# Attention sweep of the second GNN layer: variance sum of squares split between GpSimd and VectorE, leaky-ReLU cut into pieces inside the VectorE chain, and an adjusted ScalarE order

A Trainium2 kernel in raw Bass, reviewed for correctness before it was run.

## The reference

~~~python
import numpy as np
import jax
import jax.numpy as jnp
def _softmax(x, axis=-1):
    return jax.nn.softmax(x, axis=axis)
def _gelu(x):
    return jax.nn.gelu(x, approximate=True)
def _silu(x):
    return jax.nn.silu(x)
def _sigmoid(x):
    return jax.nn.sigmoid(x)
def _layernorm(x, axis=-1, eps=1e-05):
    m = jnp.mean(x, axis=axis, keepdims=True)
    v = jnp.var(x, axis=axis, keepdims=True)
    return (x - m) / jnp.sqrt(v + eps)
def _scatter_add(tgt, idx, src, axis=0):
    return tgt.at[idx].add(src)
def _segment_sum(src, seg, n):
    return jax.ops.segment_sum(src, seg, n)
kernel_name = 'mk_gnn_resnorm_d4_gnn_r16_9fa0d0'
def setup_inputs(seed: int=0):
    np.random.seed(seed)
    _w = jnp.asarray
    def _rec_inputs():
        import jax
        import jax.numpy as jnp
        _gk = jax.random.key(seed)
        x = -0.0005121 + 1.001 * jax.random.normal(jax.random.fold_in(_gk, 1), (6250, 64), jnp.float32)
        _s = jax.random.randint(jax.random.fold_in(_gk, 2), (100000,), 0, 6250, jnp.int32)
        _d = jax.random.randint(jax.random.fold_in(_gk, 3), (100000,), 0, 6250, jnp.int32)
        _loop = jnp.arange(6250, dtype=jnp.int32)
        src = jnp.concatenate([_s, _d, _loop])
        dst = jnp.concatenate([_d, _s, _loop])
        _o = jnp.argsort(dst, stable=True)
        src = src[_o]
        dst = dst[_o]
        edge_attr_64 = 0.000189758 + 1.00013 * jax.random.normal(jax.random.fold_in(_gk, 12), (206250, 64), jnp.float32)
        return (x, src, dst, edge_attr_64)
    x, src, dst, edge_attr_64 = _rec_inputs()
    def _L0_gnn_setup():
        import jax, jax.numpy as jnp
        import numpy as np
        N_NODES = 3125
        N_EDGES = 50000
        IN_F = 64
        OUT_F = 64
        BN_EPS = 1e-05
        key = jax.random.key(seed)
        k1, k2, k3 = jax.random.split(key, 3)
        x = jax.random.normal(k1, (N_NODES, IN_F), dtype=jnp.float32)
        edge_index = jax.random.randint(k2, (2, N_EDGES), 0, N_NODES, dtype=jnp.int64)
        W = jax.random.normal(k3, (IN_F, OUT_F), dtype=jnp.float32) * (1.0 / np.sqrt(IN_F))
        b = jnp.zeros((OUT_F,), dtype=jnp.float32)
        gamma = jnp.ones((OUT_F,), dtype=jnp.float32)
        beta = jnp.zeros((OUT_F,), dtype=jnp.float32)
        return {'x': x, 'edge_index': edge_index, 'W': W, 'b': b, 'gamma': gamma, 'beta': beta}
    _L0_gnn_all = _L0_gnn_setup()
    _L0_gnn_in = {k: v for k, v in _L0_gnn_all.items() if k in ('W', 'b', 'gamma', 'beta')}
    del _L0_gnn_all
    def _L1_gnn_setup():
        import jax, jax.numpy as jnp
        import numpy as np
        N, E, D, H = (6250, 50000, 64, 4)
        O = D
        def _ln(x, g, b, eps=1e-05):
            m = x.mean(-1, keepdims=True)
            v = ((x - m) ** 2).mean(-1, keepdims=True)
            return (x - m) * jax.lax.rsqrt(v + eps) * g + b
        def _leaky(x):
            return jnp.where(x >= 0, x, 0.01 * x)
        key = jax.random.key(seed)
        ks = jax.random.split(key, 12)
        def xavier(k, shape):
            lim = np.sqrt(6.0 / (shape[-2] + shape[-1]))
            return jax.random.uniform(k, shape, jnp.float32, -lim, lim)
        return {'x': jax.random.normal(ks[0], (N, D), jnp.float32), 'edge_index': jax.random.randint(ks[1], (2, E), 0, N, jnp.int32), 'edge_feature': jax.random.normal(ks[2], (E, D), jnp.float32), 'Kv2v': xavier(ks[3], (H, D, O)), 'Ke2v': xavier(ks[4], (H, D, O)), 'Vv2v': xavier(ks[5], (H, D, O)), 'Ve2v': xavier(ks[6], (H, D, O)), 'Wu': xavier(ks[7], (H, 2 * O, 2 * O)), 'bu': jnp.zeros((H, 2 * O), jnp.float32), 'ln_g': jnp.ones((H, 2 * O), jnp.float32), 'ln_b': jnp.zeros((H, 2 * O), jnp.float32), 'Wm': xavier(ks[8], (H, 2 * O, O)), 'bm': jnp.zeros((H, O), jnp.float32), 'mln_g': jnp.ones((H, O), jnp.float32), 'mln_b': jnp.zeros((H, O), jnp.float32), 'Wc': xavier(ks[9], (H * O, O)), 'bc': jnp.zeros((O,), jnp.float32), 'bn_g': jnp.ones((O,), jnp.float32), 'bn_b': jnp.zeros((O,), jnp.float32)}
    _L1_gnn_all = _L1_gnn_setup()
    _L1_gnn_in = {k: v for k, v in _L1_gnn_all.items() if k in ('Kv2v', 'Ke2v', 'Vv2v', 'Ve2v', 'Wu', 'bu', 'ln_g', 'ln_b', 'Wm', 'bm', 'mln_g', 'mln_b', 'Wc', 'bc', 'bn_g', 'bn_b')}
    del _L1_gnn_all
    def _L2_gnn_setup():
        import jax, jax.numpy as jnp
        import numpy as np
        N_NODES = 3125
        N_EDGES = 50000
        D_FEAT = 64
        key = jax.random.key(seed)
        k_x, k_e, k_w = jax.random.split(key, 3)
        x = jax.random.normal(k_x, (N_NODES, D_FEAT), dtype=jnp.float32)
        edge_index = jax.random.randint(k_e, (2, N_EDGES), 0, N_NODES, dtype=jnp.int64)
        W = jax.random.normal(k_w, (D_FEAT, D_FEAT), dtype=jnp.float32) / np.sqrt(D_FEAT)
        b = jnp.zeros((D_FEAT,), dtype=jnp.float32)
        return {'x': x, 'edge_index': edge_index, 'W': W, 'b': b}
    _L2_gnn_all = _L2_gnn_setup()
    _L2_gnn_in = {k: v for k, v in _L2_gnn_all.items() if k in ('W', 'b')}
    del _L2_gnn_all
    def _L3_gnn_setup():
        import jax, jax.numpy as jnp
        import numpy as np
        EPS = 1e-12
        def _l2_normalize(x):
            n = jnp.linalg.norm(x, axis=-1, keepdims=True)
            return x / jnp.maximum(n, EPS)
        key = jax.random.key(seed)
        k1, k2, k3 = jax.random.split(key, 3)
        N, E, D = (6250, 75000, 64)
        feat = jax.random.normal(k1, (N, D), dtype=jnp.float32)
        beta = jnp.ones((1,), dtype=jnp.float32)
        src = jax.random.randint(k2, (E,), 0, N, dtype=jnp.int32)
        dst = jax.random.randint(k3, (E,), 0, N, dtype=jnp.int32)
        return {'feat': feat, 'beta': beta, 'src': src, 'dst': dst}
    _L3_gnn_all = _L3_gnn_setup()
    _L3_gnn_in = {k: v for k, v in _L3_gnn_all.items() if k in ('beta',)}
    del _L3_gnn_all
    return {'x': x, 'src': src, 'dst': dst, 'edge_attr_64': edge_attr_64, 'L0_gnn_W': _L0_gnn_in['W'], 'L0_gnn_b': _L0_gnn_in['b'], 'L0_gnn_gamma': _L0_gnn_in['gamma'], 'L0_gnn_beta': _L0_gnn_in['beta'], 'L1_gnn_Kv2v': _L1_gnn_in['Kv2v'], 'L1_gnn_Ke2v': _L1_gnn_in['Ke2v'], 'L1_gnn_Vv2v': _L1_gnn_in['Vv2v'], 'L1_gnn_Ve2v': _L1_gnn_in['Ve2v'], 'L1_gnn_Wu': _L1_gnn_in['Wu'], 'L1_gnn_bu': _L1_gnn_in['bu'], 'L1_gnn_ln_g': _L1_gnn_in['ln_g'], 'L1_gnn_ln_b': _L1_gnn_in['ln_b'], 'L1_gnn_Wm': _L1_gnn_in['Wm'], 'L1_gnn_bm': _L1_gnn_in['bm'], 'L1_gnn_mln_g': _L1_gnn_in['mln_g'], 'L1_gnn_mln_b': _L1_gnn_in['mln_b'], 'L1_gnn_Wc': _L1_gnn_in['Wc'], 'L1_gnn_bc': _L1_gnn_in['bc'], 'L1_gnn_bn_g': _L1_gnn_in['bn_g'], 'L1_gnn_bn_b': _L1_gnn_in['bn_b'], 'L2_gnn_W': _L2_gnn_in['W'], 'L2_gnn_b': _L2_gnn_in['b'], 'L3_gnn_beta': _L3_gnn_in['beta']}
def reference(x, src, dst, edge_attr_64, L0_gnn_W, L0_gnn_b, L0_gnn_gamma, L0_gnn_beta, L1_gnn_Kv2v, L1_gnn_Ke2v, L1_gnn_Vv2v, L1_gnn_Ve2v, L1_gnn_Wu, L1_gnn_bu, L1_gnn_ln_g, L1_gnn_ln_b, L1_gnn_Wm, L1_gnn_bm, L1_gnn_mln_g, L1_gnn_mln_b, L1_gnn_Wc, L1_gnn_bc, L1_gnn_bn_g, L1_gnn_bn_b, L2_gnn_W, L2_gnn_b, L3_gnn_beta):
    import jax
    import jax.numpy as jnp
    def _L0_gnn_ref(x, edge_index, W, b, gamma, beta):
        import jax, jax.numpy as jnp
        import numpy as np
        N_NODES = 3125
        N_EDGES = 50000
        IN_F = 64
        OUT_F = 64
        BN_EPS = 1e-05
        N = x.shape[0]
        loop = jnp.arange(N, dtype=edge_index.dtype)
        src = jnp.concatenate([edge_index[0], loop])
        dst = jnp.concatenate([edge_index[1], loop])
        deg = jnp.zeros((N,), dtype=x.dtype).at[dst].add(1.0)
        dinv = jnp.where(deg > 0, jax.lax.rsqrt(deg), 0.0)
        norm = dinv[src] * dinv[dst]
        h = x @ W
        msg = h[src] * norm[:, None]
        out = jax.ops.segment_sum(msg, dst, num_segments=N) + b
        mean = jnp.mean(out, axis=0)
        var = jnp.mean((out - mean) ** 2, axis=0)
        out = (out - mean) * jax.lax.rsqrt(var + BN_EPS) * gamma + beta
        return jax.nn.relu(out)
    def _L1_gnn_ref(x, edge_index, edge_feature, Kv2v, Ke2v, Vv2v, Ve2v, Wu, bu, ln_g, ln_b, Wm, bm, mln_g, mln_b, Wc, bc, bn_g, bn_b):
        import jax, jax.numpy as jnp
        import numpy as np
        N, E, D, H = (6250, 50000, 64, 4)
        O = D
        def _ln(x, g, b, eps=1e-05):
            m = x.mean(-1, keepdims=True)
            v = ((x - m) ** 2).mean(-1, keepdims=True)
            return (x - m) * jax.lax.rsqrt(v + eps) * g + b
        def _leaky(x):
            return jnp.where(x >= 0, x, 0.01 * x)
        src, dst = (edge_index[0], edge_index[1])
        n = x.shape[0]
        scale = 1.0 / np.sqrt(2.0 * O).astype(np.float32)
        heads = []
        for h in range(Kv2v.shape[0]):
            K_v = x @ Kv2v[h]
            V_v = x @ Vv2v[h]
            K_E = edge_feature @ Ke2v[h]
            V_E = edge_feature @ Ve2v[h]
            q_i = K_v[dst]
            alpha = jnp.concatenate([q_i * K_v[src], q_i * K_E], axis=1) * scale
            gate = jax.nn.sigmoid(_ln(alpha, ln_g[h], ln_b[h]))
            m = jnp.concatenate([V_v[src], V_E], axis=1)
            m = (m @ Wu[h] + bu[h]) * gate
            m = _leaky(_ln(m @ Wm[h] + bm[h], mln_g[h], mln_b[h]))
            heads.append(jax.ops.segment_sum(m, dst, num_segments=n))
        hv = jnp.concatenate(heads, axis=1)
        out = hv @ Wc + bc
        mu = out.mean(0)
        var = ((out - mu) ** 2).mean(0)
        out = (out - mu) * jax.lax.rsqrt(var + 1e-05) * bn_g + bn_b
        return _leaky(out) + x
    def _L2_gnn_ref(x, edge_index, W, b):
        import jax, jax.numpy as jnp
        import numpy as np
        N_NODES = 3125
        N_EDGES = 50000
        D_FEAT = 64
        src = edge_index[0]
        dst = edge_index[1]
        n_nodes = x.shape[0]
        x_j = x[src]
        msg = jax.nn.relu(jnp.einsum('ed,df->ef', x_j, W) + b)
        out = jax.ops.segment_sum(msg, dst, num_segments=n_nodes)
        return out
    def _L3_gnn_ref(feat, beta, src, dst):
        import jax, jax.numpy as jnp
        import numpy as np
        EPS = 1e-12
        def _l2_normalize(x):
            n = jnp.linalg.norm(x, axis=-1, keepdims=True)
            return x / jnp.maximum(n, EPS)
        N = feat.shape[0]
        nh = _l2_normalize(feat)
        e = beta[0] * jnp.sum(nh[src] * nh[dst], axis=-1)
        emax = jax.ops.segment_max(e, dst, num_segments=N)
        emax = jnp.where(jnp.isfinite(emax), emax, 0.0)
        p = jnp.exp(e - emax[dst])
        psum = jax.ops.segment_sum(p, dst, num_segments=N)
        p = p / jnp.maximum(psum[dst], EPS)
        msg = feat[src] * p[:, None]
        out = jax.ops.segment_sum(msg, dst, num_segments=N)
        return out
    edge_index = jnp.stack([src, dst])
    x = _layernorm(x + _L0_gnn_ref(x, edge_index, L0_gnn_W, L0_gnn_b, L0_gnn_gamma, L0_gnn_beta), axis=-1)
    x = _layernorm(x + _L1_gnn_ref(x, edge_index, edge_attr_64, L1_gnn_Kv2v, L1_gnn_Ke2v, L1_gnn_Vv2v, L1_gnn_Ve2v, L1_gnn_Wu, L1_gnn_bu, L1_gnn_ln_g, L1_gnn_ln_b, L1_gnn_Wm, L1_gnn_bm, L1_gnn_mln_g, L1_gnn_mln_b, L1_gnn_Wc, L1_gnn_bc, L1_gnn_bn_g, L1_gnn_bn_b), axis=-1)
    x = _layernorm(x + _L2_gnn_ref(x, edge_index, L2_gnn_W, L2_gnn_b), axis=-1)
    x = _layernorm(x + _L3_gnn_ref(x, L3_gnn_beta, src, dst), axis=-1)
    return x
_drawn_inputs = setup_inputs
def setup_inputs(seed=0):
    import zlib
    import numpy as np
    out = dict(_drawn_inputs(seed))
    spreads = {'L0_gnn_b': (0.0, 0.8),
     'L0_gnn_gamma': (1.0, 0.2),
     'L0_gnn_beta': (0.0, 0.1),
     'L1_gnn_bu': (0.0, 0.311),
     'L1_gnn_ln_g': (1.0, 0.6),
     'L1_gnn_ln_b': (0.0, 0.737),
     'L1_gnn_bm': (0.0, 0.1),
     'L1_gnn_mln_g': (1.0, 0.2),
     'L1_gnn_mln_b': (0.0, 0.342),
     'L1_gnn_bc': (0.0, 0.8),
     'L1_gnn_bn_g': (1.0, 0.2),
     'L1_gnn_bn_b': (0.0, 0.1),
     'L2_gnn_b': (0.0, 0.1)}
    factors = {}
    for name, (base, spread) in spreads.items():
        noise = np.random.default_rng([zlib.crc32(name.encode()), seed]).standard_normal(out[name].shape)
        drawn = base * np.exp(spread * noise) if base else spread * noise
        out[name] = jnp.asarray(drawn.astype(out[name].dtype))
    for name, factor in factors.items():
        out[name] = (out[name] * factor).astype(out[name].dtype)
    return out
~~~

## The kernel before

This version passed the check below.

Parts that the change does not touch are left out, as marked.

~~~python
from contextlib import ExitStack
import concourse.bass as bass
from concourse import mybir
F32 = mybir.dt.float32
BF16 = mybir.dt.bfloat16
I32 = mybir.dt.int32
ALU = mybir.AluOpType
ACT = mybir.ActivationFunctionType
AX = mybir.AxisListType.X
DVE = mybir.EngineType.DVE
PE = mybir.EngineType.PE
ACTE = mybir.EngineType.Activation
SPE = mybir.EngineType.SP
P = 128
N = 6250
E = 206250
D = 64
H = 4
G = 4
U = 4
T = -(-E // (P * U * G)) * U * G
NG = T // G
NBK = NG // U
NC = -(-N // P)
NP = NC * P
WIN = P
NW = NP + G * WIN
RUN = 256
RUNS = T * P // RUN
EDGES = NC + 1
PART = 10
NB = 7
BC = NC // NB
ROW1 = D + H * D
PAIR = D + 2 * H * D
SUM3 = D + 1
EPS = 1e-5
EPS1 = 128 * EPS
EPS_NORM = 1e-12
NBLK = -(-NP // 512)
TC = [min(P, T - i) for i in range(0, T, P)]
S = 8
R = T // S
SU = 4
KEY = 13
DUP = 256.0
DD = 7
CH_N = 392
GRP = 4 * CH_N
HALF = 2 * GRP
SLOTS = 4
NU = -(-NC // 2)
W_N = 448
WIDE = 2 * W_N
NQ = NP // WIDE
ASLOTS = 4
XB = 4
BIG = 1.0e30
ARENA = 26112
MAGIC = float(0x5F3759DF)
# ... lines 61 to 73 left out
def gnn(nc, a, out):
    ctx = ExitStack()
    with ctx:
        def sb(name, shape, dt=F32):
            return ctx.enter_context(nc.sbuf_tensor(name, shape, dt))
        def sem(name):
            return ctx.enter_context(nc.semaphore(name))
        def dram(name, shape, dt=F32):
            return nc.dram_tensor(name, shape, dt, kind="Internal").ap()
# ... lines 83 to 227 left out
        psum = ctx.enter_context(nc.psum_tensor("psum", [P, 8, 512], F32))
# ... lines 229 to 281 left out
        kv_in = [sem(f"kv_in{s}") for s in range(U)]
        keys_in = [sem(f"keys_in{s}") for s in range(U)]
        hot_in = [sem(f"hot_in{s}") for s in range(2)]
        hot_kept = [sem(f"hot_kept{s}") for s in range(2)]
        edge0_in = [sem(f"edge0_in{s}") for s in range(2)]
        keys0_done = sem("keys0_done")
        keys0_out = sem("keys0_out")
        keys_kept = [sem(f"keys_kept{s}") for s in range(2)]
        xn_in = sem("xn_in")
        ea_in = [sem(f"ea_in{s}") for s in range(U)]
        products = sem("products")
        row_in = sem("dst_row_in")
        near_in = [sem(f"near_in{z}") for z in range(2)]
        hot_turned = sem("hot_turned")
        q_done = sem("q_done")
        q_out = sem("q_out")
        stats1 = sem("stats1")
        chain1 = sem("chain1")
        normed = sem("normed")
        alpha_t = sem("alpha_t")
        gated = sem("gated")
        xt_turned = sem("xt_turned")
        xt_ready = sem("xt_ready")
        m_done = sem("m_done")
        gm_ready = sem("gm_ready")
        o_done = sem("o_done")
        o_taken = sem("o_taken")
        chain2 = sem("chain2")
        sums1 = sem("sums1")
        added1 = sem("added1")
        y_affine = sem("y_affine")
        msg_ready = sem("msg_ready")
        CH = 15
        C2 = 1
        block = ctx.enter_context(nc.Block())
        loads = [
            (dst_t[:, :], a["dst_t"]),
            (base_b, a["dst_t"][0:1, :].to_broadcast([P, T])), (fm, a["x_t"]),
            (src_t[:, :], a["src_t"]),
            (xn, a["x"].rearrange("(p c) d -> p c d", c=NC)),
            (w0[:, :], a["w0"]), (w2[:, :], a["w2"]), (kv[:, :], a["kv"]),
            (ke[D:P, :], a["ke"]), (wu[:, :, :], a["wu"]), (wm[:, :, :], a["wm"]),
            (wc[:, :, :], a["wc"]), (cols[:, :, :], a["cols"]), (vecs[:, :], a["vecs"]),
            (bm_row[:, :, :], a["bm"]), (mg[:, :], a["mg"].to_broadcast([P, H * D])),
            (mb[:, :], a["mb"].to_broadcast([P, H * D])), (b2[:, :], a["b2"].to_broadcast([P, D])),
            (beta3[:, :], a["beta3"].to_broadcast([P, 1])),
        ]
        ALL_IN = 16 * len(loads)
        marks, vcount = {}, [0]
        act_order = ["deg", "bn0", "relu0", "ln0"] + [f"fm{i}" for i in range(NBLK)] + \
                    ["bn1", "ln1", "ln2", "nrm", "ln3"]
        act_number = {name: i + 1 for i, name in enumerate(act_order)}
        pe_number, at = {}, 0
        for name, count in [("fuse", 1), ("table0", NB), ("self0", NBLK), ("key_turn", len(TC)), ("fold0", 2), ("y0_n", NB), ("x1_f", NB), ("table1", NB),
                            ("wc", NBLK), ("y1_n", NB), ("x2_f", NB), ("table2", NB), ("y2_n", NB),
# ... lines 337 to 367 left out
        def _(dve):
            V = nc.vector
# ... lines 370 to 379 left out
            def rows_norm(dst, src, spare, name):
                total, mean = small[:, 0:NC], dn[:, :]
                link(V.tensor_reduce(total, src, AX, ALU.add))
                link(V.tensor_scalar(mean, total, 1.0 / D, None, ALU.mult))
                link(V.tensor_tensor(src, src, wide(mean), ALU.subtract))
                link(V.tensor_tensor(spare, src, src, ALU.mult))
                link(V.tensor_reduce(total, spare, AX, ALU.add))
                link(V.tensor_scalar(total, total, 1.0 / D, EPS, ALU.mult, ALU.add), mark=name)
                act_done(name)
# ... lines 389 to 404 left out
            def evict(name, *ops):
                for b in range(NB):
                    dve.wait_ge(pe_batch, pe_number[name, b])
                    for op in ops:
                        link(op(slice(b * BC, (b + 1) * BC), node_ps[b % 2]), mark=f"{name}{b}")
            def spaced(ps, n):
                return ps[:, 0:BC * P].rearrange("p (c d) -> p c d", c=BC)[:, :, 0:n]
            def one_hot(dst, g):
# ... lines 413 to 500 left out
            def hot(g, k, s):
                after(dve, hot_kept[s % 2], 16 * (2 * k + s // 2))
                one_hot(hot_out[s % 2], g).then_inc(hot_made, 1)
            def put(r, k, s, inside):
                z = s % 2
                last = DD * r
# ... lines 507 to 512 left out
                dve.wait_ge(dedup, last + 2)
                V.tensor_reduce(degs[:, :], same, AX, ALU.add).then_inc(dedup, 1)
                after(dve, reused, r - 2)
                dve.wait_ge(dedup, last + 3)
# ... lines 517 to 538 left out
            def add_heads(at_, mark):
                for j, head in enumerate(stream_heads(DVE)):
                    own = at_[:, bass.ds(head, 1)]
                    link(V.tensor_tensor(own, own, at_[:, N + 1 + j:N + 2 + j], ALU.add), mark=mark)
            take_halves(dense0, both)
            add_heads(both, "heads0")
            for half in range(2):
                dve.wait_ge(pe_batch, pe_number["fold0", half])
                own = acc[0:D, 0, half * HALF:(half + 1) * HALF].rearrange("p (i n) -> p i n", n=CH_N)
                link(V.tensor_tensor(own, own, psum[0:D, :, 0:CH_N], ALU.add), mark=f"fold0{half}")
            link(V.tensor_tensor(fm, acc[0:D, 0, 0:NP], dinv_cols, ALU.mult))
            link(V.tensor_scalar(fm, fm, vecs[:, 0:1], None, ALU.add))
            bn_vectors("bn0", vecs[:, 1:2], vecs[:, 2:3], fm)
            evict("y0_n", lambda c, ps: V.tensor_tensor(xa[:, c, :], spaced(ps, D), xn[:, c, :], ALU.add))
            rows_norm(xn, xa, xb, "ln0")
            evict("x1_f", lambda c, ps: V.tensor_copy(fm_c[:, c, :], spaced(ps[0:D], P)))
            for b in range(NB):
                dve.wait_ge(pe_batch, pe_number["table1", b])
# ... lines 557 to 569 left out
            for s in range(2):
                link(V.memset(o_sq[s], P * EPS), mark="sweep1")
            Q = G * H
            def halves(p):
                return p.rearrange("p t (a n) -> p t a n", a=2)
            def product(g, k, s):
                dve.wait_ge(kv_in[s], 64 * (k + 1))
                dve.wait_ge(keys_in[s], 16 * (k + 1))
                dve.wait_ge(q_out, 2 * (g + 1))
                V.tensor_tensor(halves(pair[s][:, :, D:PAIR]), halves(pair[s][:, :, D:PAIR]),
                                q.unsqueeze(2).to_broadcast([P, G, 2, H * D]), ALU.mult).then_inc(products, 1)
            def turn_hot(g):
# ... lines 582 to 584 left out
                                ALU.is_equal).then_inc(hot_turned, 1)
            def sweep1(i, k, s, inside):
                now = [inside or 0 <= i - lag < NG for lag in range(5)]
                z, odd = s % 2, (s + 1) % 2
                def stats(t):
                    for h in range(H):
                        V.bn_stats(st[:, t * H + h, :], halves(pair[s][:, :, D:PAIR])[:, t, :, h * D:(h + 1) * D]
                                   ).then_inc(stats1, 1)
                def gate_m(h):
                    dve.wait_ge(m_done, H * (i - 1) + h + 1)
                    dve.wait_ge(gated, H * (i - 1) + h + 1)
                    V.scalar_tensor_tensor(gm[odd][:, h, :, :].rearrange("p t n -> p (t n)"),
                                           psum[:, 4 + h % 2, :], cols[:, 0, h:h + 1],
                                           gate[:, h % 2, :], ALU.add, ALU.mult).then_inc(gm_ready, 1)
                if now[0]:
                    after(dve, chain1, i * CH)
                    dve.wait_ge(products, i + 1)
                    stats(0)
                    stats(1)
                if now[1]:
                    after(dve, o_done, 2 * (i - 2))
                    gate_m(0)
                if now[0]:
                    stats(2)
                    stats(3)
                if now[1]:
                    gate_m(1)
                if now[4]:
                    dve.wait_ge(y_affine, 2 * (i - 3))
                    V.scalar_tensor_tensor(y[z], y[z], 0.01, y[z], ALU.mult, ALU.max).then_inc(msg_ready, 1)
                n = [0]
                def small_step(ins):
                    ins.then_inc(chain1, 1)
                    n[0] += 1
                def settle():
                    dve.wait_ge(chain1, i * CH + n[0])
                if now[0]:
                    dve.wait_ge(stats1, Q * (i + 1))
                if now[3]:
                    dve.wait_ge(o_taken, 2 * (i - 2))
                root = rstd[z]
                if now[2]:
                    dve.wait_ge(normed, Q * (i - 1))
                small_step(V.tensor_tensor(d2, st[:, :, 1], st[:, :, 4], ALU.subtract))
                small_step(V.tensor_tensor(sm, st[:, :, 1], st[:, :, 4], ALU.add))
                small_step(V.scalar_tensor_tensor(m2, st[:, :, 2], P * EPS1, st[:, :, 5], ALU.add, ALU.add))
                small_step(V.tensor_reduce(var[:, Q:2 * Q], o_sq[odd], AX, ALU.add))
                settle()
                small_step(V.scalar_tensor_tensor(d2, d2, P / 4.0, d2, ALU.mult, ALU.mult))
                settle()
                small_step(V.tensor_tensor(var[:, 0:Q], d2, m2, ALU.add))
                settle()
                small_step(V.tensor_scalar(root.bitcast(I32), var.bitcast(I32), -0.5, MAGIC, ALU.mult, ALU.add))
                settle()
                small_step(V.scalar_tensor_tensor(u, root, 1.0, root, ALU.mult, ALU.mult))
                settle()
                small_step(V.tensor_tensor(u, u, var, ALU.mult))
                settle()
                small_step(V.scalar_tensor_tensor(u, u, -10.0 / 3.0, u, ALU.add, ALU.mult))
                settle()
                small_step(V.scalar_tensor_tensor(root, u, 5.0, root, ALU.add, ALU.mult))
                settle()
                small_step(V.scalar_tensor_tensor(u, root, -0.5 * 0.375 ** 3 * P ** 0.5, root, ALU.mult, ALU.mult))
                settle()
                small_step(V.tensor_tensor(u, u, var, ALU.mult))
                settle()
                small_step(V.scalar_tensor_tensor(root, u, 1.5 * 0.375 * P ** 0.5, root, ALU.add, ALU.mult))
                settle()
                small_step(V.scalar_tensor_tensor(shift[z], sm, -0.5, root[:, 0:Q], ALU.mult, ALU.mult))
                assert n[0] == CH
                if now[1]:
                    gate_m(2)
                    gate_m(3)
                if inside or i + 1 < NG:
                    product(i + 1, k + (s + 1) // U, (s + 1) % U)
                if inside or i + 2 < NG:
                    turn_hot(i + 2)
                if now[3]:
                    after(dve, sums1, 2 * (i - 4))
                    V.tensor_tensor(y[odd], o_sb[odd], root[:, Q:2 * Q].unsqueeze(2).to_broadcast([P, Q, D]),
                                    ALU.mult).then_inc(chain2, 1)
            turn_hot(0)
            product(0, 0, 0)
            turn_hot(1)
            steps(dve, sweep1, NG, 8, 4, spare=U)
            dve.wait_ge(added1, 3 * NG)
            act_done(f"fm{NBLK - 1}")
            dve.wait_ge(xn_in, 16)
            scale, shift_ = bn_vectors("bn1", vecs[:, 4:5], vecs[:, 5:6], fm)
            link(V.tensor_scalar(fm, fm, scale, shift_, ALU.mult, ALU.add))
            link(V.scalar_tensor_tensor(fm, fm, 0.01, fm, ALU.mult, ALU.max), mark="y1_f")
            evict("y1_n", lambda c, ps: V.tensor_tensor(xa[:, c, :], spaced(ps, D), xn[:, c, :], ALU.add))
            link(V.tensor_tensor(xa, xa, xn, ALU.add))
            rows_norm(xn, xa, xb, "ln1")
            evict("x2_f", lambda c, ps: V.tensor_copy(fm_c[:, c, :], spaced(ps[0:D], P)))
            evict("table2", lambda c, ps: V.tensor_tensor(
                xa[:, c, :], ps[:, 0:BC * D].rearrange("p (c d) -> p c d", c=BC),
                b2[:, :].unsqueeze(1).to_broadcast([P, BC, D]), ALU.add))
            link(V.tensor_scalar(xa, xa, 0.0, None, ALU.max), mark="t2")
            take_halves(dense2, acc[:, 0, 0:NP])
            add_heads(acc[:, 0, 0:NP], "heads2")
            evict("y2_n", lambda c, ps: V.tensor_tensor(xa[:, c, :], spaced(ps, D), xn[:, c, :], ALU.add))
            rows_norm(xn, xa, xb, "ln2")
            link(V.tensor_tensor(xb, xn, xn, ALU.mult))
            link(V.tensor_reduce(small[:, 0:NC], xb, AX, ALU.add), mark="nrm")
            act_done("nrm")
            link(V.tensor_scalar(small[:, 0:NC], small[:, 0:NC], EPS_NORM, None, ALU.max))
            link(V.reciprocal(dn[:, :], small[:, 0:NC]))
            for side in range(2):
                link(V.tensor_tensor(nh_two[:, :, side, :], xn, wide(dn[:, :]), ALU.mult), mark="nh")
            link(V.tensor_scalar(gap_b[:, :], beta3[:, :], -1.0, None, ALU.mult))
            link(V.tensor_tensor(gap_b[:, :], gap_b[:, :], beta3[:, :], ALU.max))
            link(V.tensor_scalar(gap_b[:, :], gap_b[:, :], -4.0, -4.0, ALU.mult, ALU.add))
            link(V.tensor_scalar(far_i[:, :], ident[:, :], gap_b[:, 0:1], None, ALU.mult))
# ... lines 699 to 712 left out
            for n in range(NU * NQ):
# ... lines 714 to 716 left out
                after(dve, m_peak, n - 6)
                own = acc[:, 0:z, col * WIDE:(col + 1) * WIDE].rearrange("p a (i n) -> p a i n", i=2)
                V.tensor_tensor(own, own, psum[:, 4 * b:4 * b + 4, 0:W_N].rearrange("p (i a) n -> p a i n", a=2)[:, 0:z],
                                ALU.max).then_inc(m_peak, 1)
            dve.wait_ge(m_peak, NU * NQ)
            link(V.tensor_tensor(peak, peak, acc[:, 1, 0:NP], ALU.max))
            for j, head in enumerate(heads):
                at_ = peak[:, bass.ds(head, 1)]
                link(V.tensor_tensor(at_, at_, peak[:, N + 1 + j:N + 2 + j], ALU.max))
            for j, head in enumerate(heads):
                link(V.tensor_copy(peak[:, N + 1 + j:N + 2 + j], peak[:, bass.ds(head, 1)]), mark="peak")
# ... lines 728 to 748 left out
            def add_weights(n):
# ... lines 750 to 754 left out
                if u == 0:
                    after(dve, x_merged, w)
                    V.tensor_copy(own, new).then_inc(x_den, 1)
                else:
                    dve.wait_ge(x_den, n - 1)
                    V.tensor_tensor(own, own, new, ALU.add).then_inc(x_den, 1)
                if u == NU - 1 and i == 1:
                    dve.wait_ge(x_den, n + 1)
# ... lines 763 to 785 left out
        def _(act):
            A = nc.scalar
# ... lines 788 to 806 left out
            for r in range(2):
                A.dma_start(key_rows[r], key_runs[r:r + 1].to_broadcast([P, S, P])).then_inc(rows_in[r], 16)
            def keys_out(g, k, s, inside):
                z = s % 2
                after(act, keys_kept[z], 16 * (2 * k + s // 2))
# ... lines 812 to 817 left out
            dve_done("bn0_vec")
            A.activation(fm, fm, ACT.Relu, bias=small[0:D, 56:57], scale=small[0:D, 54:55]).then_inc(act_step, 1)
            root("ln0", small[:, 0:NC])
            dve_done("sweep1")
            def take_q(g, j):
                act.wait_ge(q_done, 2 * g + j + 1)
                after(act, products, g)
                A.activation(q[:, 2 * j:2 * j + 2, :].rearrange("p t n -> p (t n)"), psum[:, 7, :],
                             ACT.Copy).then_inc(q_out, 1)
            def sweep1(i, k, s, inside):
                now = [inside or 0 <= i - lag < NG for lag in range(6)]
                z, odd = s % 2, (s + 1) % 2
                if inside and s == 0:
                    held[:] = group_bases(ACTE, i - 5, U)
                if now[5] and not inside:
                    held[s:s + 1] = group_bases(ACTE, i - 5, 1)
                def take_sums():
                    act.wait_ge(sums1, 2 * (i - 4))
                    after(act, added1, 3 * (i - 5))
                    for half in range(2):
                        own = acc[:, half, bass.ds(held[s], 1)]
                        A.activation(own, psum[:, half, 0:1], ACT.Identity, bias=own).then_inc(added1, 1)
                    A.activation(acc[:, :, 1:NW][:, :, bass.ds(held[s], G * WIN - 1)], psum[:, 0:2, 1:G * WIN],
                                 ACT.Copy).then_inc(added1, 1)
                def norm(g, slot, z, h):
                    after(act, alpha_t, H * g + h - 1)
                    for t in range(G):
                        at_ = pair[slot][:, t, D:PAIR].rearrange("p (a n) -> p a n", a=2)[:, :, h * D:(h + 1) * D]
                        to = normal[h % 2][:, t, :].rearrange("p (a d) -> p a d", a=2)
                        n = t * H + h
                        A.activation(to, at_, ACT.Identity, bias=shift[z][:, n:n + 1],
                                     scale=rstd[z][:, n:n + 1]).then_inc(normed, 1)
                def sigmoid(h):
                    act.wait_ge(alpha_t, H * (i - 1) + h + 1)
                    after(act, gm_ready, H * (i - 1) + h - 1)
                    A.activation(gate[:, h % 2, :], psum[:, 2 + h % 2, :], ACT.Sigmoid,
                                 bias=cols[:, 2, h:h + 1], scale=cols[:, 1, h:h + 1]).then_inc(gated, 1)
                def take_o(j):
                    act.wait_ge(o_done, 2 * (i - 2) + j + 1)
                    pair = slice(2 * j * H, 2 * (j + 1) * H)
                    ps = psum[:, 6, :].rearrange("p (q d) -> p q d", d=D)
                    A.activation(o_sq[z][:, pair, 0:D], ps, ACT.Square, scale=(P / D) ** 0.5)
                    A.activation(o_sb[z][:, pair, :], ps, ACT.Copy).then_inc(o_taken, 1)
                if now[1]:
                    sigmoid(0)
                    sigmoid(1)
                if now[0]:
                    act.wait_ge(xt_turned, i + 1)
                    after(act, m_done, H * (i - 3))
                    A.activation(xt[s][0:D].rearrange("p t n -> p (t n)"), psum[0:D, 7, :],
                                 ACT.Copy).then_inc(xt_ready, 1)
                if now[1]:
                    norm(i - 1, (s + 3) % U, odd, 2)
                if now[5]:
                    take_sums()
                if now[1]:
                    norm(i - 1, (s + 3) % U, odd, 3)
                if inside or i + 1 < NG:
                    take_q(i + 1, 0)
                if now[1]:
                    sigmoid(2)
                if now[2]:
                    after(act, chain2, C2 * (i - 3))
                    take_o(0)
                if inside or i + 1 < NG:
                    take_q(i + 1, 1)
                if now[1]:
                    sigmoid(3)
                if now[0]:
                    act.wait_ge(chain1, CH * (i + 1))
                    norm(i, s, z, 0)
                    norm(i, s, z, 1)
                if now[2]:
                    take_o(1)
            held = [None] * U
            for j in range(2):
                take_q(0, j)
            steps(act, sweep1, NG, 8, 5, spare=U)
            for i in range(NBLK):
                act.wait_ge(pe_batch, pe_number["wc", i])
                n = min(512, NP - 512 * i)
                A.activation(fm[:, 512 * i:512 * i + n], psum[0:D, i % 4, 0:n], ACT.Identity,
                             bias=vecs[:, 3:4]).then_inc(act_step, 1)
            root("bn1", small[0:D, 51:52])
            root("ln1", small[:, 0:NC])
            root("ln2", small[:, 0:NC])
            root("nrm", small[:, 0:NC])
            dve_done("sweep3")
            for n in range(NU * NQ):
# ... lines 907 to 909 left out
                A.activation(far_w[n % 2][:, 0:z, :], blk_a[n % ASLOTS][:, 0:z, :], ACT.Relu, bias=one_col[:, 0:1],
                             scale=-1.0).then_inc(m_far, 1)
            def take(w):
                act.wait_ge(x_sums, 4 * (w + 1))
# ... lines 914 to 927 left out
        def _(pe):
            M = nc.tensor
# ... lines 930 to 938 left out
            def to_nodes(src, n):
                return lambda c, ps, j: M.transpose(ps[:, j * P:j * P + n], src[0:n, c, :], ident[0:n, 0:n])
            def to_features(src):
                return lambda c, ps, j: M.transpose(ps[0:D, j * P:(j + 1) * P], src[:, c, :], ident[:, :])
            def times(w, n):
                return lambda c, ps, j: M.matmul(ps[:, j * n:(j + 1) * n], fm_c[:, c, :], w, start=True, stop=True)
            pe.wait_ge(s_load, ALL_IN)
            pe.wait_ge(s_vload, 32)
# ... lines 947 to 958 left out
            for c, n in enumerate(TC):
                if c >= 4:
                    dve_done(f"key_turn{c - 4}")
                M.transpose(psum[0:n, 4 + c % 4, 0:P], key_t[:, c * P:c * P + n], ident[:, :]).then_inc(pe_batch, 1)
            def keys(g, k, s, inside):
                z = s % 2
                pe.wait_ge(edge0_in[z], 16 * (2 * k + s // 2 + 1))
# ... lines 966 to 974 left out
            def dense(d):
                for half in range(2):
                    for u in range(NU):
                        for piece in range(2):
# ... lines 979 to 993 left out
                            else:
                                pe.wait_ge(d.sums, 16 * half + 8 * (u - NU + 2) + 4 * (piece + 1))
                                pe.sem_inc(d.used, 1)
            dense(dense0)
# ... lines 998 to 1012 left out
            def expand(g, at_z, count, j):
# ... lines 1014 to 1022 left out
                last.then_inc(q_done, 1)
            def sweep1(i, k, s, inside):
                now = [inside or 0 <= i - lag < NG for lag in range(5)]
                z, odd = s % 2, (s + 1) % 2
# ... lines 1027 to 1045 left out
                def m_u(h):
                    pe.wait_ge(xt_ready, i)
                    pe.wait_ge(ea_in[prev], 16 * ((i - 1) // U + 1) if isinstance(i, int) else 16 * (k + (s + 3) // U))
                    after(pe, gm_ready, H * (i - 1) + h - 1)
                    M.matmul(psum[:, 4 + h % 2, :], wvu[:, h, :], xt[prev].rearrange("p t n -> p (t n)"),
# ... lines 1051 to 1066 left out
                def sums(j):
                    pe.wait_ge(hot_in[z], 16 * (2 * (k - 1) + s // 2 + 1))
                    pe.wait_ge(msg_ready, i - 3)
                    for t in (2 * j, 2 * j + 1):
                        for half in range(2):
# ... lines 1072 to 1122 left out
            dve_done("heads2")
            def folded(c, ps, j):
                return M.matmul(ps[:, j * P:j * P + D], acc_c[:, c, :], fold[:, :], start=True, stop=True)
            def folded_den(c, ps, j):
                folded(c, ps, j)
                return M.matmul(ps[:, j * P + D:j * P + SUM3], den_c[:, c, :], one_col[:, :], start=True, stop=True)
# ... lines 1129 to 1159 left out
            def scores(n):
# ... lines 1161 to 1167 left out
                last.then_inc(x_dots, 1)
            def weigh(n):
                m, i = n // 2, n % 2
                u, w = m % NU, m // NU
# ... lines 1172 to 1188 left out
            for n in range(2 * NU * NQ):
                if n + 2 < 2 * NU * NQ:
                    scores(n + 2)
                weigh(n)
            dve_done("den3")
            dve_done("heads3")
            node_pass("y3_n", folded_den)
        @block.gpsimd
        def _(pool):
            K = nc.gpsimd
# ... lines 1199 to 1201 left out
            K.iota(trash[:, :], [[NP, S]], base=N * NP, channel_multiplier=1).then_inc(s_iota, 1)
            pool.wait_ge(s_load, ALL_IN)
            dst_runs = a["dst_l"].rearrange("p t -> (p t)").rearrange("(r n) -> r n", n=RUN)
            for c in range(EDGES):
                if c % PART == 0:
                    pool.wait_ge(dve_step, marks[f"run{c // PART}"])
                K.indirect_dma_start(out=runs_i[:, c, :], out_offset=None, in_=dst_runs,
                                     in_offset=bass.IndirectOffsetOnAxis(ap=run_idx[:, c:c + 1], axis=0)
                                     ).then_inc(run_in[c // PART], 16)
            def gather(dst, table, idx, landed):
                pool.sem_inc(gather_go, 1)
                for t in range(G):
                    K.indirect_dma_start(out=dst[:, t, :], out_offset=None, in_=table,
                                         in_offset=bass.IndirectOffsetOnAxis(ap=idx[:, t:t + 1], axis=0)
                                         ).then_inc(landed, 16)
            def next_block(blk, r, landed, copied):
                for s in range(U):
                    after(pool, landed[s], 64 * (blk - 1))
                K.tensor_copy(idx_blk[r][:, :], src_t[:, bass.ds(blk * U * G, U * G)]).then_inc(copied, 1)
            def blocks(body, landed, copied, first=1):
                def pair_of(kk, inside):
                    for r in range(2):
                        blk = 2 * kk + r
                        pool.wait_ge(copied, blk + 1)
                        for s in range(U):
                            if s == U // 2 and (inside or blk + 1 < NBK):
                                next_block(blk + 1, (r + 1) % 2, landed, copied)
                            body(blk * U + s, s, idx_blk[r][:, s * G:(s + 1) * G])
                        if not inside and blk + 1 == NBK:
                            break
                next_block(0, 0, landed, copied)
                for kk in range(first):
                    pair_of(kk, False)
                with pool.Fori(first, NBK // 2) as kk:
                    pair_of(kk, True)
                pair_of(NBK // 2, False)
            def put(r, k, s, inside):
                pool.wait_ge(cells_ready, r + 1)
                for j in range(S):
                    q = j // (S // 2)
                    if j % (S // 2) == 0:
                        after(pool, put_done[q], 16 * (S // 2) * r)
                        pool.sem_inc(put_go, 1)
                    K.indirect_dma_start(out=adj, out_offset=bass.IndirectOffsetOnAxis(ap=put_idx[s][:, j:j + 1], axis=0),
                                         in_=put_val[s][:, j:j + 1], in_offset=None, compute_op=ALU.add
                                         ).then_inc(put_done[q], 16)
                pool.sem_inc(reused, 1)
            pool.wait_ge(filled, 16 * (2 * NC + 1))
            steps(pool, put, R, SU, u=SU, spare=2)
            pool.wait_ge(dve_step, marks["sweep1"])
            def affine(g, z):
                y4 = y[z].rearrange("p (t h) d -> p t (h d)", t=G)
                pool.wait_ge(chain2, C2 * (g + 1))
                K.tensor_tensor(y4, y4, mg[:, :].unsqueeze(1).to_broadcast([P, G, H * D]),
                                ALU.mult).then_inc(y_affine, 1)
                pool.wait_ge(y_affine, 2 * g + 1)
                K.tensor_tensor(y4, y4, mb[:, :].unsqueeze(1).to_broadcast([P, G, H * D]),
                                ALU.add).then_inc(y_affine, 1)
            Q = G * H
            def sweep1(g, s, idx):
                z = s % 2
                after(pool, normed, Q * (g - 3))
                after(pool, xt_turned, g - 3)
                gather(pair[s][:, :, 0:ROW1], table1, idx, kv_in[s])
                if not isinstance(g, int) or g >= 5:
                    affine(g - 5, 1 - z)
            blocks(sweep1, kv_in, idx_ready, 2)
            for g in range(NG, NG + 5):
                affine(g - 5, (g - 5) % 2)
        @block.sync
        def _(sp):
            def dve_done(mark):
                sp.wait_ge(dve_step, marks[mark])
            for dst, src in loads:
                sp.dma_start(dst, src).then_inc(s_load, 16)
            dve_done("v_zero")
            sp.dma_start(v_blocks[0:D, :, 0:D], a["vv_t"]).then_inc(s_vload, 16)
            sp.dma_start(v_blocks[D:P, :, D:P], a["ve_t"]).then_inc(s_vload, 16)
            adj_rows = adj.rearrange("(p c n) o -> p c (n o)", p=P, c=NC)
            dve_done("zeros")
            for c in range(NC):
                for half in range(2):
                    sp.dma_start(adj_rows[:, c, half * HALF:(half + 1) * HALF], zeros).then_inc(filled, 16)
            sp.dma_start(table1q[NP:NP + WIN, :], zeros[:, 0:H * D]).then_inc(filled, 16)
            dve_done("deg")
            def whole_group(kept, g):
                if isinstance(g, int):
                    return kept[g, :, :]
                return kept[bass.ds(g, 1), :, :].rearrange("o p n -> (o p) n")
            def keep(g, k, s, inside):
                z = s % 2
                after(sp, keys0_done, 2 * (g - 1))
                sp.dma_start(edge0[z].rearrange("p t n -> p (t n)"), a["edge_t"][:, bass.ds(g * G * P, G * P)]
                             ).then_inc(edge0_in[z], 16)
                if inside or g >= 1:
                    send(g - 1, 1 - z)
            def send(g, z):
# ... lines 1299 to 1302 left out
                sp.dma_start(whole_group(kept_keys, g), keys0[z]).then_inc(keys_kept[z], 16)
            def key_tiles(r, k, s, inside):
                if inside or r >= 2:
                    sp.wait_ge(dedup, DD * (r - 2) + 1)
                    sp.dma_start(key_rows[s % 2], key_runs[bass.ds(r, 1)].to_broadcast([P, S, P])
                                 ).then_inc(rows_in[s % 2], 16)
                keep(2 * r, 2 * k + s // 2, 2 * (s % 2), inside)
                keep(2 * r + 1, 2 * k + s // 2, 2 * (s % 2) + 1, True)
            steps(sp, key_tiles, R, SU, u=SU, spare=2)
# ... lines 1312 to 1314 left out
            def blocks_in(d):
                for half in range(2):
                    for u in range(NU):
                        for piece in range(2):
                            n = (half * NU + u) * 2 + piece
                            after(sp, d.used, n - SLOTS + 1)
                            at_ = half * HALF + piece * GRP
                            sp.dma_start(blk[n % SLOTS][:, 0:len(sides(u)), :], pair_rows(u, slice(at_, at_ + GRP))
                                         ).then_inc(d.blk_in[n % SLOTS], 16)
# ... lines 1324 to 1338 left out
            Q = G * H
            def edges(g, k, s, inside):
                if inside or g >= 6:
                    z = s % 2
                    after(sp, sums1, 2 * (g - 7))
                    sp.dma_start(onehot[z].rearrange("p t w -> p (t w)"), whole_group(kept_hot, g - 6)
                                 ).then_inc(hot_in[z], 16)
                if inside or g < NG:
                    after(sp, normed, Q * (g - 3))
                    sp.dma_start(pair[s][:, :, ROW1:PAIR], whole_group(kept_keys, g).rearrange("p (t n) -> p t n", t=G)
# ... lines 1349 to 1394 left out
def kernel(**inputs):
# ... lines 1396 to 1427 left out
    aps = {n: nc.dram_tensor("in_" + n, v.shape, mybir.dt.from_np(v.dtype), kind="ExternalInput").ap()
           for n, v in arrays.items()}
    out = nc.dram_tensor("out", (N, D), F32, kind="ExternalOutput").ap()
# ... lines 1431 to 1434 left out
~~~

## The change

The change takes work off VectorE's critical path in the first edge sweep. GpSimd now adds the upper half of each row of squares onto the lower half, so VectorE reduces 33 columns instead of 65, with the epsilon column moved to index 0. The leaky-ReLU is cut into eight pieces that fill the gaps between the dependent small steps of the reciprocal-root chain. ScalarE also takes the first half of the next group's q out of PSUM one norm earlier, so that bank 7 comes free sooner.

~~~diff
--- before.py
+++ after.py
@@ -305,8 +305,9 @@
         m_done = sem("m_done")
         gm_ready = sem("gm_ready")
         o_done = sem("o_done")
         o_taken = sem("o_taken")
+        o_folded = sem("o_folded")
         chain2 = sem("chain2")
         sums1 = sem("sums1")
         added1 = sem("added1")
         y_affine = sem("y_affine")
@@ -608,46 +609,60 @@
                     stats(2)
                     stats(3)
                 if now[1]:
                     gate_m(1)
-                if now[4]:
-                    dve.wait_ge(y_affine, 2 * (i - 3))
-                    V.scalar_tensor_tensor(y[z], y[z], 0.01, y[z], ALU.mult, ALU.max).then_inc(msg_ready, 1)
                 n = [0]
+                piece = Q // 8
+                def leaky(part):
+                    if now[4]:
+                        if part == 0:
+                            dve.wait_ge(y_affine, 2 * (i - 3))
+                        own = y[z][:, part * piece:(part + 1) * piece, :]
+                        done = V.scalar_tensor_tensor(own, own, 0.01, own, ALU.mult, ALU.max)
+                        if part == 7:
+                            done.then_inc(msg_ready, 1)
                 def small_step(ins):
                     ins.then_inc(chain1, 1)
                     n[0] += 1
                 def settle():
                     dve.wait_ge(chain1, i * CH + n[0])
                 if now[0]:
                     dve.wait_ge(stats1, Q * (i + 1))
-                if now[3]:
-                    dve.wait_ge(o_taken, 2 * (i - 2))
                 root = rstd[z]
                 if now[2]:
                     dve.wait_ge(normed, Q * (i - 1))
                 small_step(V.tensor_tensor(d2, st[:, :, 1], st[:, :, 4], ALU.subtract))
                 small_step(V.tensor_tensor(sm, st[:, :, 1], st[:, :, 4], ALU.add))
                 small_step(V.scalar_tensor_tensor(m2, st[:, :, 2], P * EPS1, st[:, :, 5], ALU.add, ALU.add))
-                small_step(V.tensor_reduce(var[:, Q:2 * Q], o_sq[odd], AX, ALU.add))
                 settle()
                 small_step(V.scalar_tensor_tensor(d2, d2, P / 4.0, d2, ALU.mult, ALU.mult))
+                if now[3]:
+                    dve.wait_ge(o_folded, 2 * (i - 2))
+                small_step(V.tensor_reduce(var[:, Q:2 * Q], o_sq[odd][:, :, 0:D // 2 + 1], AX, ALU.add))
                 settle()
                 small_step(V.tensor_tensor(var[:, 0:Q], d2, m2, ALU.add))
+                leaky(0)
                 settle()
                 small_step(V.tensor_scalar(root.bitcast(I32), var.bitcast(I32), -0.5, MAGIC, ALU.mult, ALU.add))
+                leaky(1)
                 settle()
                 small_step(V.scalar_tensor_tensor(u, root, 1.0, root, ALU.mult, ALU.mult))
+                leaky(2)
                 settle()
                 small_step(V.tensor_tensor(u, u, var, ALU.mult))
+                leaky(3)
                 settle()
                 small_step(V.scalar_tensor_tensor(u, u, -10.0 / 3.0, u, ALU.add, ALU.mult))
+                leaky(4)
                 settle()
                 small_step(V.scalar_tensor_tensor(root, u, 5.0, root, ALU.add, ALU.mult))
+                leaky(5)
                 settle()
                 small_step(V.scalar_tensor_tensor(u, root, -0.5 * 0.375 ** 3 * P ** 0.5, root, ALU.mult, ALU.mult))
+                leaky(6)
                 settle()
                 small_step(V.tensor_tensor(u, u, var, ALU.mult))
+                leaky(7)
                 settle()
                 small_step(V.scalar_tensor_tensor(root, u, 1.5 * 0.375 * P ** 0.5, root, ALU.add, ALU.mult))
                 settle()
                 small_step(V.scalar_tensor_tensor(shift[z], sm, -0.5, root[:, 0:Q], ALU.mult, ALU.mult))
@@ -855,9 +870,9 @@
                 def take_o(j):
                     act.wait_ge(o_done, 2 * (i - 2) + j + 1)
                     pair = slice(2 * j * H, 2 * (j + 1) * H)
                     ps = psum[:, 6, :].rearrange("p (q d) -> p q d", d=D)
-                    A.activation(o_sq[z][:, pair, 0:D], ps, ACT.Square, scale=(P / D) ** 0.5)
+                    A.activation(o_sq[z][:, pair, 1:D + 1], ps, ACT.Square, scale=(P / D) ** 0.5)
                     A.activation(o_sb[z][:, pair, :], ps, ACT.Copy).then_inc(o_taken, 1)
                 if now[1]:
                     sigmoid(0)
                     sigmoid(1)
@@ -869,12 +884,12 @@
                 if now[1]:
                     norm(i - 1, (s + 3) % U, odd, 2)
                 if now[5]:
                     take_sums()
+                if inside or i + 1 < NG:
+                    take_q(i + 1, 0)
                 if now[1]:
                     norm(i - 1, (s + 3) % U, odd, 3)
-                if inside or i + 1 < NG:
-                    take_q(i + 1, 0)
                 if now[1]:
                     sigmoid(2)
                 if now[2]:
                     after(act, chain2, C2 * (i - 3))
@@ -1248,13 +1263,20 @@
                 pool.sem_inc(reused, 1)
             pool.wait_ge(filled, 16 * (2 * NC + 1))
             steps(pool, put, R, SU, u=SU, spare=2)
             pool.wait_ge(dve_step, marks["sweep1"])
-            def affine(g, z):
+            def fold(g, z, j):
+                pool.wait_ge(o_taken, 2 * g + j + 1)
+                own = o_sq[z][:, 2 * j * H:2 * (j + 1) * H, :]
+                low, high = own[:, :, 1:D // 2 + 1], own[:, :, D // 2 + 1:D + 1]
+                K.tensor_tensor(low, low, high, ALU.add).then_inc(o_folded, 1)
+            def weigh(g, z):
                 y4 = y[z].rearrange("p (t h) d -> p t (h d)", t=G)
                 pool.wait_ge(chain2, C2 * (g + 1))
                 K.tensor_tensor(y4, y4, mg[:, :].unsqueeze(1).to_broadcast([P, G, H * D]),
                                 ALU.mult).then_inc(y_affine, 1)
+            def offset(g, z):
+                y4 = y[z].rearrange("p (t h) d -> p t (h d)", t=G)
                 pool.wait_ge(y_affine, 2 * g + 1)
                 K.tensor_tensor(y4, y4, mb[:, :].unsqueeze(1).to_broadcast([P, G, H * D]),
                                 ALU.add).then_inc(y_affine, 1)
             Q = G * H
@@ -1262,13 +1284,24 @@
                 z = s % 2
                 after(pool, normed, Q * (g - 3))
                 after(pool, xt_turned, g - 3)
                 gather(pair[s][:, :, 0:ROW1], table1, idx, kv_in[s])
+                if not isinstance(g, int) or g >= 4:
+                    fold(g - 4, z, 0)
                 if not isinstance(g, int) or g >= 5:
-                    affine(g - 5, 1 - z)
+                    weigh(g - 5, 1 - z)
+                if not isinstance(g, int) or g >= 4:
+                    fold(g - 4, z, 1)
+                if not isinstance(g, int) or g >= 5:
+                    offset(g - 5, 1 - z)
             blocks(sweep1, kv_in, idx_ready, 2)
             for g in range(NG, NG + 5):
-                affine(g - 5, (g - 5) % 2)
+                if g < NG + 4:
+                    fold(g - 4, g % 2, 0)
+                weigh(g - 5, (g - 5) % 2)
+                if g < NG + 4:
+                    fold(g - 4, g % 2, 1)
+                offset(g - 5, (g - 5) % 2)
         @block.sync
         def _(sp):
             def dve_done(mark):
                 sp.wait_ge(dve_step, marks[mark])
~~~

## The check

The check is the build for the chip, then a run in the instruction-level simulator with its race detector on. The run must end, and the outputs must be finite and agree with the reference within bounds. The ways it can end:

A. it passes
B. a data race: two accesses to the same memory (SBUF, PSUM or DRAM) that nothing orders, a PSUM bank conflict among them
C. a semaphore race: a wait that different increments can meet, or an increment or clear that is not ordered with a wait and can change what the wait sees
D. deadlock or hang: instructions wait on each other for ever, whether the build finds the cycle, the simulator stops, or the run times out
E. NaN or inf turns up in an output or on the way
F. wrong values: finite, but they differ from the reference by more than the check allows
G. a read of memory that was never written or still holds another tile's data, or an access out of bounds
H. the build refuses the kernel: no space, an operand or instruction that the hardware rules do not allow, or a check of the builder such as low-precision accumulation
I. the chip stops the program with an error

## The review, before the run

Constants: E = 206250 gives T = 1616, NG = 404, NBK = 101, Q = 16.

**`o_sq` layout.** The memset fills the whole tile with `P * EPS`. ScalarE now writes columns `1:D + 1`, so column 0 keeps epsilon. The fold adds 33..64 onto 1..32, and VectorE reduces `0:D // 2 + 1`. The result is still the 64 squares plus one epsilon. The in-place add has identical input and output addresses, so it is safe.

**`o_sq` ordering.** ScalarE writes group g at its step g+2 and signals through the following `o_sb` copy (`o_taken`). The old version relied on the same in-order signal. GpSimd waits `o_taken >= 2*g + j + 1`, and its parity `z` matches g-4. VectorE waits `o_folded >= 2*(i - 2)`, which is both halves of groups through i-3. Slot reuse is held by `after(act, chain2, C2 * (i - 3))`, which follows the reduce of the earlier occupant. `o_sb` lost its direct wait but is ordered through `o_taken`, fold and `o_folded`.

**Unguarded reduces.** Steps 0 to 2 read memset values. ScalarE's `chain1` wait of `CH * (i + 1)` puts those reads before its first overwrites. Step 407 rereads slot 0, last holding group 402, which was ordered by the wait at step 405.

**Counts.** Folds in the body cover groups 0..399 and the tail covers 400..403, so 808 increments meet the last wait of 2*404 at i = 406. `weigh` and `offset` keep two `y_affine` increments per group for 0..403. The small steps still number 15, matching `CH`. The reduce is the fifth, and the settle after it covers it before `var` is read whole.

**Leaky pieces.** `piece` = 2, and eight pieces cover all 16 rows of `y[z]`. Part 0 waits for `y_affine`, and part 7 alone increments `msg_ready`. VectorE is in order, so that increment covers parts 0 to 6, the pattern ScalarE already used for `o_sq`. The next write of this slot waits on `sums1`. Every `settle()` is still present after a piece is inserted.

**Deadlock through GpSimd.** VectorE step i needs GpSimd step i+1. That step needs `gather(i+1)` (normed through i-3), `o_taken` for i-3 (ScalarE step i-1) and `chain2 >= i-3` (VectorE step i-1). All of these belong to earlier steps. VectorE step i already depended on GpSimd step i+1 through `y_affine` and `kv_in`. GpSimd's gather comes before the fold, so `product(i+1)` is not starved.

**Later `msg_ready`.** It now follows the waits on `normed >= Q*(i-1)` and `o_folded`. The first comes from step i-1 of ScalarE and TensorE; the second comes from GpSimd, whose `o_taken` and `chain2` waits are met in step i-1 of ScalarE and VectorE. TensorE step i blocking in `sums` cannot hold them back.

**ScalarE order (least trust).** `take_q(i + 1, 0)` now stands before `norm(i - 1, ..., 3)`. It waits on `q_done`, so TensorE must issue `expand(i+1, ...)` for j = 0 before the head-3 transposes of group i-1, which need that norm. If TensorE places those transposes first, the two engines wait on each other for ever. The TensorE schedule is not shown and is unchanged. The old order was compatible with either placement. The move is useful only if the expansion already comes early, which makes that placement the likelier one. The other wait, `products >= i+1`, is met in VectorE step i-1. The `normed` and `q_out` increments each keep their own order, and bank 7 is still handed over by `q_done` and `q_out`.

**Build.** GpSimd touches only SBUF here, as it must, since the Trainium skill's PSUM page gives it no PSUM access. One more semaphore is added. The local name `fold` shadows a tensor only inside the GpSimd block, and no shown line there uses that tensor. The added symbolic waits in the loop have the form of existing ones.

**Numerics.** Only the summation order changes.

Chances: A 0.80, B 0.04, C 0.01, D 0.10, E 0.01, F 0.01, G 0.01, H 0.02, I 0.00.

Forecast: A.

## The result

The version failed with a data race.

~~~text
RaceCondition: Single-core race (core 0)
WRITE(arena) without proper synchronization with prior op READ(arena) which is DVE instruction #20741, but this WRITE is only synchronized with DVE instructions through #20740.
Prior Instruction I-2730 : DVE TensorScalarPtr wait:S[chain1]>=6074 out=[dt.float32@arena_set+28976:[[29248, 128], [1, 16]]] in=[dt.float32@arena_set+28880:[[29248, 128], [1, 16]], -0.5, dt.float32@arena_set+28912:[[29248, 128], [1, 16]]] op0=AluOpType.mult reverse0=False op1=AluOpType.mult reverse1=False apply_transpose=False is_tensor_scalar_addr=False is_scalar_tensor_tensor=True is_tensor_tensor_scan=False negate_second_output=False  update:S[chain1]++1
Current Instruction I-2741 : DVE TensorTensor out=[dt.float32@arena_set+28880:[[29248, 128], [1, 16]]] in=[dt.float32@arena_set+28705:[[29248, 128], [6, 16]], dt.float32@arena_set+28708:[[29248, 128], [6, 16]]] op=AluOpType.add  update:S[chain1]++1
~~~

## The repair

A later version passed the same check. Against the failing version:

~~~diff
--- before.py
+++ after.py
@@ -621,18 +621,20 @@
                         if part == 7:
                             done.then_inc(msg_ready, 1)
                 def small_step(ins):
                     ins.then_inc(chain1, 1)
                     n[0] += 1
                 def settle():
                     dve.wait_ge(chain1, i * CH + n[0])
                 if now[0]:
                     dve.wait_ge(stats1, Q * (i + 1))
+                else:
+                    after(dve, chain1, i * CH)
                 root = rstd[z]
                 if now[2]:
                     dve.wait_ge(normed, Q * (i - 1))
                 small_step(V.tensor_tensor(d2, st[:, :, 1], st[:, :, 4], ALU.subtract))
                 small_step(V.tensor_tensor(sm, st[:, :, 1], st[:, :, 4], ALU.add))
                 small_step(V.scalar_tensor_tensor(m2, st[:, :, 2], P * EPS1, st[:, :, 5], ALU.add, ALU.add))
                 settle()
                 small_step(V.scalar_tensor_tensor(d2, d2, P / 4.0, d2, ALU.mult, ALU.mult))
                 if now[3]:
~~~

## Why

**What the message names.** The prior instruction multiplies +28880 by -0.5 and by +28912 and writes +28976. That is `small_step(V.scalar_tensor_tensor(shift[z], sm, -0.5, root[:, 0:Q], ALU.mult, ALU.mult))`, so +28880 is `sm`. Its wait is `chain1 >= 6074`. `settle()` waits for `i * CH + n[0]`, and 6074 = 404 * 15 + 14, so it is the fifteenth small step of step 404.

The current instruction adds two stride-6 columns three apart (+28705 and +28708) into `sm`. That is `small_step(V.tensor_tensor(sm, st[:, :, 1], st[:, :, 4], ALU.add))`, the next write of `sm`, in step 405. It is a write after read on one engine. VectorE was known to be synchronised only through #20740, the instruction before the `shift` write, which the last `settle()` covers.

**Why nothing orders it.** `sm` is read only by the last small step, and no `settle()` follows that step. In steady state `after(dve, chain1, i * CH)` at the top of the next step covers it, but that line stands under `if now[0]`. NG is 404, so steps 404 to 407 skip it.

Step 404 is still covered. `gate_m(0)` waits for `gated`; that sigmoid needs `alpha_t` of group 403, which needs the norm behind ScalarE's wait `chain1 >= CH * 404`. At step 405 `now[1]` is false too, so this path ends.

**What the change took away.** Before it, step 405 began its tail work with `dve.wait_ge(y_affine, 2 * (i - 3))`, which is 804. That count needs the affine of group 401, which waits `chain2 >= 402`. VectorE raises `chain2` to 402 at the end of step 404, after the `shift` instruction. The round trip through GpSimd therefore put the new `sm` write behind the old read. The same holds for 806 at step 406 and 808 at step 407.

The change moved this wait into `leaky(0)`, which comes after six small steps, the `sm` write among them. The `o_folded` wait also stands after it. What remains in front is `normed >= 16 * 404`, which concerns group 403 and says nothing of step 404's last small step.

The `o_taken` wait that was dropped did not give this order on the shown lines. At step 405 it asked for 806, reached in ScalarE's step 404, whose `chain2` wait is 401, a step 403 count.

`d2`, written just before, raised no complaint because its last reader was followed by settles.

**The repair.** It adds `else: after(dve, chain1, i * CH)`. At step 405 that waits for 6075, which is the increment of the `shift` instruction itself. This is a real order on the reader's completion, so it cures the hazard. It also covers steps 406 and 407, which had the same gap by the code, though the printed message names only the step 405 write. At step 404 it repeats an order that exists already.

The fold on GpSimd, the 33-column reduce, the leaky pieces and the earlier `take_q` are unchanged in the version that passed, so none of them is itself at fault.

**Not settled.** The bodies of `after` and `steps` are among the lines left out, so their form is inferred from use. Moving only the `y_affine` wait back to the top of the step would also restore the old path (not run).

## On a chip

Harm on a chip is unlikely: at step 405 four VectorE instructions stand between the read and the write (two `gate_m`, the `y` product and the `d2` subtraction), and the Trainium skill's VectorE page describes a pipe flush after each operation, though it adds that a next operation that is not held starts earlier. The stale reads that the page measures without a semaphore went away with one intervening VectorE operation, but they are read-after-write and not this case. By the shown code, the `shift` values of steps 404 to 407 belong to groups that do not exist and no `norm` reads them, so a spoiled one would not reach the output.

## The review in hindsight

The review missed it and gave B 0.04. The omission is under "Leaky pieces", in sentences that are true as far as they go: "Part 0 waits for `y_affine`" and "Every `settle()` is still present after a piece is inserted." The `y_affine` wait was judged there as a guard for `y[z]`, and the deadlock passage counted it as a dependency on GpSimd. The review did not ask what else it had ordered while it stood ahead of the small steps.

Settles order steps within one trip; none follows the last small step. The trip-to-trip guard, `after(dve, chain1, i * CH)`, is visibly under `if now[0]`, and the review never evaluated that for steps 404 to 407. Listing `sm`, `d2`, `m2`, `u` and `var` with the last reader of each in step 404 and the first writer in step 405 would have left `sm` without an edge.

The review did look at the tail, but only for `o_sq` and the counts: "The small steps still number 15, matching `CH`." Its passages on the fold, the column shift and the `take_q` order were sound in outcome, since the repaired version keeps all of that and passes. The place it trusted least was not the faulty one.

## What to carry to other kernels

When a wait is moved later or removed, list everything that stood behind it, not only the buffer it was written for; a wait on another engine can be what orders an engine behind its own earlier instructions. Check scratch that is reused every trip in the drain trips separately, with the `now[...]` conditions evaluated, because a guard under the first stage's condition is gone there. The race detector objects to same-engine write-after-read too, so before the next trip's first writer of each scratch tile there must be a wait that can be met only after the last reader has completed, directly or through a chain, or an explicit drain of that engine after the last reader, even where the value is dead.
